# A change to a kernel

A Trainium2 kernel in raw Bass. Each change is traced through the code before it is run; then its result is given, and at the end why.

## The inputs

From the reference program:

~~~python
kernel_name = 'mk_seq_preln_d2_jaxref_r8_3d6d4e'
~~~

The reference program's inputs, by name, type and shape:

~~~text
L0_attn_x: float32 [1, 2048, 128]
L0_attn_w_qkv: float32 [384, 128]
L0_attn_w_proj: float32 [128, 128]
L0_attn_q_norm_w: float32 [8]
L0_attn_k_norm_w: float32 [8]
L0_ffn_w_freq_real: float32 [128, 128]
L0_ffn_w_freq_imag: float32 [128, 128]
L0_ffn_bias: float32 [128]
L1_attn_Wq: float32 [128, 128]
L1_attn_bq: float32 [128]
L1_attn_Wk: float32 [128, 128]
L1_attn_bk: float32 [128]
L1_attn_Wv: float32 [128, 128]
L1_attn_bv: float32 [128]
L1_attn_Wo: float32 [128, 128]
L1_attn_bo: float32 [128]
L1_attn_stdp: float32 [16]
L1_ffn_Wq: float32 [128, 2560]
L1_ffn_Wkv: float32 [128, 5120]
L1_ffn_Ws: float32 [128, 40]
L1_ffn_Wd: float32 [128, 40]
L1_ffn_Wo: float32 [64, 640]
~~~

## The kernel

This version passes the check below. Parts that the changes do not touch are left out, as marked.

~~~python
from contextlib import ExitStack
import numpy as np
import concourse.bass as bass
from concourse import mybir
F32 = mybir.dt.float32
F32R = mybir.dt.float32r
BF16 = mybir.dt.bfloat16
ALU = mybir.AluOpType
ACT = mybir.ActivationFunctionType
AX = mybir.AxisListType
P = 128
T = 2048
NT = T // P
D = 128
CH = 512
NC = T // CH
TPC = CH // P
H0, D0 = 16, 8
GH = 4
NG = H0 // GH
H1, E1, D1 = 8, 5, 64
TOP = 3
LN_EPS = 1e-5
RMS_EPS = 1e-6
NEG = -1e30
NP0, NP1 = 6, 5
NS = 2
M1 = NT // 2
U1 = NC * M1
ACC = 6
RING = (4, 5, 7)
MAX0 = (-1.5, 6.0, 21.0, 44.0)
PROJ1 = (2.05, 20.5)
STAGE1 = (2.2, 3.0, 3.7)
SHARE = 704
MAX1 = 1.6
def preparation0():
    out, late = [], None
    for g in range(NG):
# ... lines 40 to 46 left out
        for c in range(NC):
            if c + 1 < NC:
                out.append((("q", g, c + 1), 1))
            if c + 2 < NC:
                out.append((("k", g, c + 2), 1))
            items = []
            for i in range(TPC):
                for b in range(c + 1):
                    n = min(GH, TPC // (i + 1)) if b == c else 1
                    items += [(("max", g, c, i, b, h, n), 1) for h in range(0, GH, n)]
            if late:
                items.insert(5, (late, 1))
            out += items + [(("m", g, c), 0.5)]
            late = ("q2", g, c)
    return out + [(late, 1)]
def preparation1():
    out = []
    for h in range(H1):
        u = U1 * h
        out.append((u - U1 - 4, ("w", h)))
        start, step = u - U1 + PROJ1[0], (PROJ1[1] - PROJ1[0]) / NT
        for n in range(NT):
            if h == 0 and n == 0:
                out.append((start, ("gates",)))
            out += [(start + step * (n + j / 3), ("proj", h, n, j)) for j in range(3)]
        for c in range(NC):
            end = start + step * TPC * (c + 1)
            out += [(end + STAGE1[0], ("hi", h, c)), (end + STAGE1[1], ("lo", h, c))]
            out += [(end + STAGE1[2] + 0.3 * w, ("t", h, c, w)) for w in range(3)]
        for c in range(NC):
            end = u + M1 * c - MAX1
            start = end - M1 if c > 1 else u - MAX1 + 0.4 if c else u - U1 + PROJ1[1] + STAGE1[2] + 0.9
            items = [("max", h, TPC * c + i, b) for i in range(TPC) for b in range(NC)]
            out += [(start + (end - start) * k / len(items), item) for k, item in enumerate(items)]
            out += [(end, ("m", h, c)), (end + 1, ("q2", h, c))]
    return sorted(out, key=lambda p: p[0])
def paced(preparation, units):
    places = {("q2", 0, c): MAX0[c] for c in range(NC)}
    places |= {("q2", g, NC - 1): units * g + MAX0[-1] for g in range(1, NG)}
    at, knots, costs = 0.0, [(0.0, -30.0)], []
    for step, cost in preparation:
        if step in places:
            knots.append((at, places[step]))
        costs.append(at)
        at += cost
    return [(float(np.interp(a, *zip(*knots))), step) for a, (step, _) in zip(costs, preparation)]
def merge(preparation, units, foreground):
    seq, i = [], 0
    for u in range(2 * units):
        while i < len(preparation) and preparation[i][0] < u / 2:
            seq.append(preparation[i][1])
            i += 1
        seq += foreground(u // 2, u % 2)
    assert i == len(preparation)
    return seq
class Ring:
    def __init__(self, seq, by_dve, by_act):
        self.turn, self.read, self.by_act, self.order = {}, {}, by_act, []
        counts = {True: 0, False: 0}
        for step in seq:
            if step[0] in by_dve + by_act:
                a = step[0] in by_act
                counts[a] += 1
                self.turn[step], self.read[step] = len(self.order), counts[a]
                self.order.append(step)
    def bank(self, step):
        return RING[self.turn[step] % len(RING)]
def build(nc, A):
    ctx = ExitStack()
    with ctx:
        def sem(name):
            return ctx.enter_context(nc.semaphore(name))
        def sbuf(stack, name, shape, dt=F32):
            return stack.enter_context(nc.sbuf_tensor(name, shape, dt))
        ps = ctx.enter_context(nc.psum_tensor("ps", [P, 8, CH], F32))
# ... lines 122 to 128 left out
        power = sbuf(ctx, "power", [P, TPC])
# ... lines 130 to 139 left out
        bd = sbuf(ctx, "bd", [P, 2, D])
        bsum = sbuf(ctx, "bsum", [P, H0])
        lden = sbuf(ctx, "lden", [P, 2, TPC, H0])
        l0 = ExitStack()
        s0 = lambda name, shape, dt=F32: sbuf(l0, name, shape, dt)
        identb = s0("identb", [P, P], BF16)
        masksb = s0("masksb", [P, 2, P], BF16)
        wqkv = s0("wqkv", [P, 3 * D])
        wproj = s0("wproj", [P, D])
        normw = s0("normw", [P, 2, D0])
        rope = s0("rope", [P, NT, 2, D0 // 2])
        mix = s0("mix", [P, P])
        bias0 = s0("bias0", [P, D])
        ms = s0("ms", [P, NT, 2 * H0])
        mxp = s0("mxp", [P, TPC, GH, NC])
# ... lines 155 to 159 left out
        qT = s0("qT", [P, 2, T], F32R)
        early = ExitStack()
        se = lambda name, shape, dt=F32: sbuf(early, name, shape, dt)
        masks = se("masks", [P, 2, P])
# ... lines 164 to 172 left out
        lt = sbuf(linear, "lt", [P, 2, 2, CH])
# ... lines 174 to 176 left out
        qkv = s0("qkv", [P, NT, 3 * D])
        linear = ExitStack()
        qfT = sbuf(linear, "qfT", [P, T])
        kf = sbuf(linear, "kf", [P, NT, D])
        vf = sbuf(linear, "vf", [P, NT, D + 2])
        linear.close()
        kM0 = s0("kM0", [P, GH, T], F32R)
        rotating = ExitStack()
        tmp = sbuf(rotating, "tmp", [P, NT, 2 * H0, D0])
        rotating.close()
        kM1 = s0("kM1", [P, GH, T], F32R)
        kM = (kM0, kM1)
        l0.close()
        l1 = ExitStack()
        s1 = lambda name, shape, dt=F32: sbuf(l1, name, shape, dt)
        z = s1("z", [P, NT, E1, D1])
        xh = s1("xh", [P, T], F32R)
        xl = s1("xl", [P, T], F32R)
# ... lines 195 to 234 left out
        s_pconst = sem("s_pconst")
# ... lines 236 to 251 left out
        s_turn0 = sem("s_turn0")
        s_read0d = sem("s_read0d")
        s_read0a = sem("s_read0a")
        s_turn1 = sem("s_turn1")
        s_read1d = sem("s_read1d")
        s_read1a = sem("s_read1a")
        s_m = sem("s_m")
        s_sc = sem("s_sc")
        s_exp = sem("s_exp")
        s_av = sem("s_av")
        s_oT = sem("s_oT")
        s_pj = sem("s_pj")
        s_res = sem("s_res")
# ... lines 265 to 308 left out
        def foreground1(u, half):
            if half == 0:
                return [("S", u)] if u < U1 * H1 else []
            seq = []
            if 0 <= u - 2 < U1 * H1:
                seq += [("V", u - 2), ("D", u - 2)]
                if (u - 1) % M1 == 0:
                    seq.append(("O", (u - 1) // M1 - 1))
            if 0 <= u - 4 < U1 * H1 and (u - 3) % M1 == 0:
                seq.append(("F", (u - 3) // M1 - 1))
            return seq
# ... lines 320 to 334 left out
        SEQ0 = merge(by_place(paced(preparation0(), 2 * N0) + after0), 2 * N0 * NG + 36, foreground0)
        NORM = {step: i for i, step in enumerate(
            [s for s in SEQ0 if s[0] in ("sd", "sd2")] + [("sd3", c) for c in range(NC)])}
        assert [s for s in SEQ0 if s[0] in ("pj", "mix")] == [
            ({"sd": "pj", "sd2": "mix"}[s[0]], s[1]) for s in NORM if s[0] != "sd3"]
        SEQ1 = merge(by_place(preparation1() + after1), U1 * H1 + 16, foreground1)
        ring0 = Ring(SEQ0, ("max", "F", "pj", "mix", "lin"), ("k", "q", "q2", "at", "lt", "lt2"))
        ring1 = Ring(SEQ1, ("proj", "max", "F", "y"), ("t", "q2", "zt"))
        def wait_read(eng, ring, step):
            a, d = (s_read0a, s_read0d) if ring is ring0 else (s_read1a, s_read1d)
            eng.wait_ge(a if step[0] in ring.by_act else d, ring.read[step])
        def wait_turn(eng, ring, step):
            eng.wait_ge(s_turn0 if ring is ring0 else s_turn1, ring.turn[step] + 1)
        def diag(c, jt):
            return max(0, P * (jt - TPC * c))
        def wait_experts(eng, m):
            if m < NT and m % 2:
                eng.wait_ge(s_gaddv, (m + 1) // 2)
            else:
                eng.wait_ge(s_gadd, m // 2 + 1 if m < NT else m - NT // 2 + 1)
        PAIRS = {r: slice((r - 1) * (2 * E1 - r) // 2, r * (2 * E1 - r - 1) // 2) for r in range(1, E1)}
        def ranks(eng, order_after, a):
# ... lines 357 to 369 left out
        def heads(i, hs):
            n = hs.stop - hs.start
            hh = slice(H0 * i + hs.start, H0 * i + hs.stop)
            a = qkv[:, :, 0:2 * D].rearrange("p n (h d) -> p n h d", d=D0)[:, :, hh, :]
            w = normw[:, i, :].unsqueeze(1).unsqueeze(1).to_broadcast([P, NT, n, D0])
            cos, sin = (rope[:, :, r, :].unsqueeze(2).to_broadcast([P, NT, n, D0 // 2]) for r in range(2))
            return a, ms[:, :, hh], tmp[:, :, hh, :], w, cos, sin
        def norm_and_rotate(eng, order_after, hs):
            half = D0 // 2
            parts = [heads(i, hs) for i in range(2)]
            for a, m, t, w, cos, sin in parts:
                ins = eng.tensor_tensor(a, a, m.unsqueeze(3).to_broadcast(list(a.shape)), ALU.mult)
            order_after(ins)
            for a, m, t, w, cos, sin in parts:
                ins = eng.tensor_tensor(a, a, w, ALU.mult)
            order_after(ins)
            for a, m, t, w, cos, sin in parts:
                eng.tensor_tensor(t[:, :, :, 0:half], a[:, :, :, 0:half], sin, ALU.mult)
                ins = eng.tensor_tensor(t[:, :, :, half:D0], a[:, :, :, half:D0], sin, ALU.mult)
            order_after(ins)
            for a, m, t, w, cos, sin in parts:
                eng.tensor_tensor(a[:, :, :, 0:half], a[:, :, :, 0:half], cos, ALU.mult)
                ins = eng.tensor_tensor(a[:, :, :, half:D0], a[:, :, :, half:D0], cos, ALU.mult)
            order_after(ins)
            for a, m, t, w, cos, sin in parts:
                eng.tensor_tensor(a[:, :, :, 0:half], a[:, :, :, 0:half], t[:, :, :, half:D0], ALU.subtract)
                ins = eng.tensor_tensor(a[:, :, :, half:D0], a[:, :, :, half:D0], t[:, :, :, 0:half], ALU.add)
            return ins
# ... lines 398 to 440 left out
        def _(pe):
            def transpose_tiles(src, ready, count):
                for c in range(NC):
                    pe.wait_ge(ready, count(c))
                    for i in range(TPC):
                        n = TPC * c + i
                        mm = pe.transpose(ps[:, c, P * i:P * (i + 1)], src[:, n, :], ident[:])
                    mm.then_inc(s_tp, 1)
            pe.wait_ge(s_load, 16 * 12)
            transpose_tiles(xn, s_xn, lambda c: c + 1)
            for n in range(NT):
# ... lines 452 to 454 left out
                pe.matmul(ps[:, 4 + n % 4, 0:3 * D], xnT[:, P * n:P * (n + 1)], wqkv[:],
                          start=True, stop=True).then_inc(s_qkv, 1)
            pe.wait_ge(s_qkvev, NT)
            pe.wait_ge(s_const, 1)
            pe.matmul(ps[:, 0, 0:P], wfreq[:, 0, :], dft[:, 0, :], start=True, stop=False)
            pe.matmul(ps[:, 0, 0:P], wfreq[:, 1, :], dft[:, 1, :], start=False, stop=True)
            pe.matmul(ps[:, 1, 0:P], wfreq[:, 1, :], dft[:, 0, :], start=True, stop=False)
            pe.matmul(ps[:, 1, 0:P], wfreq[:, 0, :], ndft[:], start=False, stop=True).then_inc(s_mixw, 1)
            pe.wait_ge(s_mixc, 1)
            pe.matmul(ps[:, 2, 0:P], ab[:, 0, :], dft[:, 0, :], start=True, stop=False)
            pe.matmul(ps[:, 2, 0:P], ab[:, 1, :], ndft[:], start=False, stop=True).then_inc(s_mixw, 1)
            pe.wait_ge(s_mixc, 2)
            def take(ring, step):
                turn = ring.turn[step]
                if turn >= len(RING):
                    wait_read(pe, ring, ring.order[turn - len(RING)])
                return ring.bank(step)
            def chunk_transposes(ring, step, src, rows=P):
                b = take(ring, step)
                for i in range(TPC):
                    mm = pe.transpose(ps[0:rows, b, P * i:P * (i + 1)], src(i), ident[:])
                return mm
            for step in SEQ0:
                kind = step[0]
                if kind == "k":
                    _, g, c = step
                    pe.wait_ge(s_stagek, g + 1)
                    chunk_transposes(ring0, step, lambda i: stagek[:, TPC * c + i, :, :].rearrange(
                        "p h r -> p (h r)")).then_inc(s_turn0, 1)
                elif kind in ("q", "q2"):
                    _, g, c = step
                    pe.wait_ge(s_stageq, g + 1)
                    if kind == "q2":
                        pe.wait_ge(s_m, NC * g + c + 1)
                    chunk_transposes(ring0, step, lambda i: stageq[:, TPC * c + i, :, :].rearrange(
                        "p h r -> p (h r)")).then_inc(s_turn0, 1)
                elif kind == "max":
                    _, g, c, i, b, h, n = step
                    bank = take(ring0, step)
                    wait_read(pe, ring0, ("q", g, c))
                    wait_read(pe, ring0, ("k", g, b))
                    w = P * (i + 1) if b == c else CH
                    for a in range(n):
                        it = TPC * c + i
                        mm = pe.matmul(ps[:, bank, w * a:w * (a + 1)], qT[:, g % 2, P * it:P * (it + 1)],
                                       kM[g % 2][:, h + a, CH * b:CH * b + w], start=True, stop=b < c)
                        if b == c:
                            mm = pe.matmul(ps[:, bank, w * (a + 1) - P:w * (a + 1)], identb[:], masksb[:, 0, :],
                                           start=False, stop=True)
                    mm.then_inc(s_turn0, 1)
                elif kind == "S":
                    u = step[1]
                    g, (c, jt) = u // (2 * N0), STEPS0[u // 2 % N0]
                    off = diag(c, jt)
                    if u >= NS:
                        pe.wait_ge(s_exp, u - NS + 1)
                    wait_read(pe, ring0, ("q2", g, c))
                    wait_read(pe, ring0, ("k", g, c))
                    for i in range(2):
                        h = 2 * (u % 2) + i
                        b = 2 * (u % NS) + i
                        mm = pe.matmul(ps[:, b, off:CH], kM[g % 2][:, h, P * jt:P * (jt + 1)],
                                       qT[:, g % 2, CH * c + off:CH * (c + 1)], start=True, stop=jt < TPC * c)
                        if jt >= TPC * c:
                            mm = pe.matmul(ps[:, b, off:off + P], identb[:], masksb[:, 1, :], start=False, stop=True)
                    mm.then_inc(s_sc, 1)
                elif kind == "V":
                    k = step[1]
                    g, (c, jt) = k // N0, STEPS0[k % N0]
                    off = diag(c, jt)
                    pe.wait_ge(s_stagev, g + 1)
                    pe.wait_ge(s_exp, 2 * k + 2)
                    if jt == 0 and g * NC + c:
                        pe.wait_ge(s_oT, g * NC + c)
# ... lines 529 to 534 left out
                elif kind == "F":
# ... lines 536 to 538 left out
                    chunk_transposes(ring0, step,
                                     lambda i: oT[:, m % 2, P * i:P * (i + 1)]).then_inc(s_turn0, 1)
                elif kind in ("at", "lt", "lt2"):
                    c = step[1]
                    if kind == "at":
                        wait_read(pe, ring0, ("F", NG - 1, c))
                    else:
                        pe.wait_ge(s_xn, NC + NORM["sd" if kind == "lt" else "sd2", c] + 1)
                    chunk_transposes(ring0, step, lambda i: xn[:, TPC * c + i, :]).then_inc(s_turn0, 1)
                elif kind == "lin":
                    i = step[1]
                    b = take(ring0, step)
                    wait_read(pe, ring0, ("lt2", i // 3))
                    pe.wait_ge(s_load1, 16 * 16)
                    if i % 3 == 0:
# ... lines 554 to 576 left out
            def numerators(c):
                if c >= 1:
                    pe.wait_ge(s_lden, c)
                for i in range(TPC):
                    n = TPC * c + i
                    pe.matmul(ps[:, c, P * i:P * (i + 1)], qfT[:, P * n:P * (n + 1)], bd[:, 0, :],
                              start=True, stop=True)
                    mm = pe.matmul(ps[:, 5, H0 * i:H0 * (i + 1)], qfT[:, P * n:P * (n + 1)], bsum[:],
                                   start=True, stop=True)
                mm.then_inc(s_lin, 1)
# ... lines 587 to 599 left out
            def transposes3(c):
                pe.wait_ge(s_xn, NC + NORM["sd3", c] + 1)
                for i in range(TPC):
                    mm = pe.transpose(ps[:, c, P * i:P * (i + 1)], xn[:, TPC * c + i, :], ident[:])
                mm.then_inc(s_tp, 1)
            def logits(c):
                pe.wait_ge(s_xnT, NC + c + 1)
                for i in range(TPC):
                    n = TPC * c + i
                    mm = pe.matmul(ps[:, 4 + c, 80 * i:80 * (i + 1)], xnT[:, P * n:P * (n + 1)],
                                   wgate[:, :, :].rearrange("p a f -> p (a f)"), start=True, stop=True)
                mm.then_inc(s_g1, 1)
# ... lines 612 to 708 left out
        def _(act):
# ... lines 710 to 712 left out
            for c in range(NC):
                act.wait_ge(s_tp, c + 1)
                nc.scalar.activation(xnT[:, CH * c:CH * (c + 1)], ps[:, c, :], ACT.Copy).then_inc(s_xnT, 1)
            for n in range(NT):
                act.wait_ge(s_qkv, n + 1)
                nc.scalar.activation(qkv[:, n, :], ps[:, 4 + n % 4, 0:3 * D], ACT.Copy).then_inc(s_qkvev, 1)
            act.wait_ge(s_ms, 1)
            nc.scalar.activation(msg[:, :, :, 0:GH], msg[:, :, :, 0:GH], ACT.Sqrt, bias=eps[:, 1:2],
                                 scale=1.0 / D0).then_inc(s_rms, 1)
            act.wait_ge(s_mixw, 1)
            nc.scalar.activation(ab[:], ps[:, 0:2, 0:P], ACT.Copy).then_inc(s_mixc, 1)
            act.wait_ge(s_mixw, 2)
            nc.scalar.activation(mix[:], ps[:, 2, 0:P], ACT.Copy, scale=1.0 / D).then_inc(s_mixc, 1)
            act.wait_ge(s_load1, 16 * 16)
            nc.scalar.activation(stdp[:, 1, :], stdp[:, 0, :], ACT.Exp, scale=-1.0).then_inc(s_lina, 1)
            act.wait_ge(s_pconst, 1)
            for step in SEQ0:
                kind = step[0]
                if kind in ("k", "q", "q2"):
                    _, g, c = step
                    wait_turn(act, ring0, step)
                    if g >= 2:
                        act.wait_ge(s_sc, 2 * N0 * (g - 1))
                    b = ring0.bank(step)
                    if kind == "k":
                        if g == 1:
                            act.wait_ge(s_pconst, 2)
                        for h in range(GH):
                            rows = slice(32 * h, 32 * h + 32)
                            ins = nc.scalar.activation(kM[g % 2][rows, h, CH * c:CH * (c + 1)], ps[rows, b, :],
                                                       ACT.Copy)
                        ins.then_inc(s_read0a, 1)
                    else:
                        nc.scalar.activation(qT[:, g % 2, CH * c:CH * (c + 1)], ps[:, b, :],
                                             ACT.Copy).then_inc(s_read0a, 1)
                elif kind == "S":
                    u = step[1]
                    off = diag(*STEPS0[u // 2 % N0])
                    act.wait_ge(s_sc, u + 1)
                    if u >= NP0:
                        act.wait_ge(s_av, (u - NP0) // 2 + 1)
                    b = 2 * (u % NS)
                    nc.scalar.activation(pbuf0[:, u % NP0, :, off:CH], ps[:, b:b + 2, off:CH], ACT.Exp,
                                         scale=float(D0) ** -0.5).then_inc(s_exp, 1)
                elif kind == "O":
                    _, g, c = step
                    m = g * NC + c
                    act.wait_ge(s_av, N0 * g + LAST0[c])
                    if m >= 2:
                        wait_turn(act, ring0, ("F", (m - 2) // NC, (m - 2) % NC))
                    nc.scalar.activation(oT[:, m % 2, :], ps[:, ACC, :], ACT.Copy).then_inc(s_oT, 1)
                elif step == ("rest", 0):
                    act.wait_ge(s_ms, 2)
                    nc.scalar.activation(msg[:, :, :, GH:], msg[:, :, :, GH:], ACT.Sqrt, bias=eps[:, 1:2],
                                         scale=1.0 / D0).then_inc(s_rms, 1)
                elif kind in ("at", "lt", "lt2"):
                    c = step[1]
                    wait_turn(act, ring0, step)
                    nc.scalar.activation(xnT[:, CH * c:CH * (c + 1)], ps[:, ring0.bank(step), :],
                                         ACT.Copy).then_inc(s_read0a, 1)
                elif kind == "ex":
                    i = step[1]
                    if i % 3 == 0:
                        wait_read(act, ring0, ("lin", i))
                    else:
                        act.wait_ge(s_lq, i - i // 3)
                    w = 2 * D if i % 3 else CH
                    nc.scalar.activation(lt[:, i % 2, 0, 0:w], lt[:, i % 2, 0, 0:w], ACT.Exp).then_inc(s_lina, 1)
            def tokens(c):
                act.wait_ge(s_tp, NC + c + 1)
                q = slice(CH * c, CH * (c + 1))
                nc.scalar.activation(xh[:, q], ps[:, c, :], ACT.Copy)
                nc.scalar.activation(xnT[:, q], ps[:, c, :], ACT.Copy).then_inc(s_xnT, 1)
            for c in range(NC + 1):
                if c < NC:
                    act.wait_ge(s_at, c + 1)
                    nc.scalar.activation(aT[:, CH * c:CH * (c + 1)], ps[:, c, :], ACT.Copy).then_inc(s_aT, 1)
                if c >= 3:
                    tokens(c - 3)
# ... lines 792 to 799 left out
            for step in SEQ1:
# ... lines 801 to 844 left out
                elif kind == "zt":
# ... lines 846 to 850 left out
                    nc.scalar.activation(zT[:, n % 2, 0:2, :].rearrange("p a t -> p (a t)"), ps[:, b, 0:2 * P],
                                         ACT.Copy)
                    nc.scalar.activation(zT[0:64, n % 2, 2, :], ps[0:64, b, 2 * P:3 * P], ACT.Copy).then_inc(s_read1a, 1)
        @block.vector
        def _(dve):
            v = nc.vector
            order = [0]
            def link(ins):
                order[0] += 1
                ins.then_inc(s_dve, 1)
                dve.wait_ge(s_dve, order[0])
            def statistics(first, count):
                for n in range(first, first + count):
                    ins = v.bn_stats(stats[:, n, :], x[:, n, :])
                link(ins)
                for n in range(first, first + count):
                    ins = v.bn_aggr(meanvar[:, n, :], stats[:, n, :])
                ins.then_inc(s_mv, 1)
            def norm(first, count):
                for n in range(first, first + count):
                    ins = v.tensor_scalar(xn[:, n, :], x[:, n, :], meanvar[:, n, 0:1], rstd[:, n:n + 1],
                                          ALU.subtract, ALU.mult)
                    if n % TPC == TPC - 1:
                        ins.then_inc(s_xn, 1)
# ... lines 875 to 877 left out
            dve.wait_ge(s_load, 16 * 12)
            statistics(0, NT)
            dve.wait_ge(s_std, 1)
            link(v.reciprocal(rstd[:], std[:]))
            norm(0, NT)
            v.tensor_copy(identb[:], ident[:])
            v.tensor_copy(masksb[:], masks[:])
            v.tensor_scalar(ndft[:], dft[:, 1, :], -1.0, None, ALU.mult).then_inc(s_const, 1)
            dve.wait_ge(s_qkvev, NT)
            def squares(hs):
                for i in range(2):
                    a, _, t, _, _, _ = heads(i, hs)
                    ins = v.tensor_tensor(t, a, a, ALU.mult)
                link(ins)
                for i in range(2):
                    _, m, t, _, _, _ = heads(i, hs)
                    ins = v.tensor_reduce(m, t, AX.X, ALU.add)
                ins.then_inc(s_ms, 1)
# ... lines 896 to 901 left out
            link(norm_and_rotate(v, link, first))
            dve.wait_ge(s_pconst, 1)
            for step in SEQ0:
                kind = step[0]
# ... lines 906 to 923 left out
                elif kind == "stageq":
                    g = step[1]
                    if g:
                        wait_turn(dve, ring0, ("q2", g - 1, NC - 1))
                    gq = qkv[:, :, 32 * g:32 * (g + 1)].rearrange("p n (h d) -> p n h d", d=D0)
                    v.tensor_copy(stageq[:, :, :, 2 * D0:3 * D0].bitcast(F32R), gq)
                    v.tensor_copy(stageq[:, :, :, 0:D0].bitcast(F32R), gq)
                    link(v.memset(stageq[:, :, :, 24:25], 0.0))
                    v.tensor_tensor(stageq[:, :, :, D0:2 * D0], gq, stageq[:, :, :, 0:D0],
                                    ALU.subtract).then_inc(s_stageq, 1)
                elif kind == "max":
                    _, g, c, i, b, h, n = step
                    wait_turn(dve, ring0, step)
                    w = P * (i + 1) if b == c else CH
                    v.tensor_reduce(mxp[:, i, h:h + n, b],
                                    ps[:, ring0.bank(step), 0:w * n].rearrange("p (h k) -> p h k", h=n),
                                    AX.X, ALU.max).then_inc(s_read0d, 1)
                    last = step
                elif kind == "m":
                    _, g, c = step
                    wait_read(dve, ring0, last)
                    if g or c:
                        dve.wait_ge(s_m, NC * g + c)
                    link(v.tensor_reduce(mx[:], mxp[:, :, :, 0:c + 1], AX.X, ALU.max))
                    v.tensor_scalar(stageq[:, TPC * c:TPC * (c + 1), :, 24:25].bitcast(F32R), mx[:].unsqueeze(3),
                                    -1.0, None, ALU.mult).then_inc(s_m, 1)
                elif kind == "F":
                    _, g, c = step
                    wait_turn(dve, ring0, step)
                    if g or c:
                        wait_read(dve, ring0, ("F", g, c - 1) if c else ("F", g - 1, NC - 1))
                    o = ps[:, ring0.bank(step), :].rearrange("p (n h r) -> p n h r", n=TPC, h=GH)
                    link(v.reciprocal(rden[:].unsqueeze(3), o[:, :, :, D0:D0 + 1]))
                    dst = xn[:, TPC * c:TPC * (c + 1), 32 * g:32 * (g + 1)].rearrange("p n (h d) -> p n h d", d=D0)
                    v.tensor_tensor(dst, o[:, :, :, 0:D0], rden[:].unsqueeze(3).to_broadcast([P, TPC, GH, D0]),
                                    ALU.mult).then_inc(s_read0d, 1)
                elif kind in ("pj", "mix"):
                    c = step[1]
                    xc = x[:, TPC * c:TPC * (c + 1), :]
                    wait_turn(dve, ring0, step)
                    v.tensor_tensor(xc, ps[:, ring0.bank(step), :].rearrange("p (n d) -> p n d", n=TPC), xc,
                                    ALU.add).then_inc(s_read0d, 1)
                    wait_read(dve, ring0, step)
                    if kind == "mix":
# ... lines 968 to 971 left out
                elif kind in ("ln", "ln2"):
                    c = step[1]
                    wait_read(dve, ring0, ("at" if kind == "ln" else "lt", c))
                    dve.wait_ge(s_rstd, NORM["sd" + kind[2:], c] + 1)
                    norm(TPC * c, TPC)
# ... lines 977 to 1026 left out
            def quotients(c):
                dve.wait_ge(s_lin, 2 + c)
                ld = lden[:, c % 2]
                v.tensor_scalar(ld, ps[:, 5, 0:TPC * H0].rearrange("p (n h) -> p n h", n=TPC), 1e-6, None,
                                ALU.add).then_inc(s_lden, 1)
                dve.wait_ge(s_lden, c + 1)
                link(v.reciprocal(ld, ld))
                v.tensor_tensor(a_n[:, TPC * c:TPC * (c + 1), :].rearrange("p n (h d) -> p n h d", d=D0),
                                ps[:, c, :].rearrange("p (n h d) -> p n h d", n=TPC, h=H0),
                                ld.unsqueeze(3).to_broadcast([P, TPC, H0, D0]), ALU.mult).then_inc(s_lind, 1)
            def residual(c):
                dve.wait_ge(s_pj, c + 1)
                xc = x[:, TPC * c:TPC * (c + 1), :]
                ins = v.tensor_tensor(xc, ps[:, 6 + c % 2, :].rearrange("p (n d) -> p n d", n=TPC), xc, ALU.add)
                ins.then_inc(s_res, 1)
                dve.wait_ge(s_res, NC + c + 1)
                link(v.tensor_tensor(xc, xc, blin[:, 2, :].unsqueeze(1).to_broadcast([P, TPC, D]), ALU.add))
                statistics(TPC * c, TPC)
# ... lines 1045 to 1152 left out
        def _(pool):
            g_ = nc.gpsimd
            order = [0]
            def link(ins):
                order[0] += 1
                ins.then_inc(s_pool, 1)
                pool.wait_ge(s_pool, order[0])
            g_.memset(stageq[:, :, :, 24:32], 0.0)
            g_.memset(stagek[:, :, :, 24:25], 1.0)
            g_.memset(stagek[:, :, :, 25:32], 0.0)
            g_.memset(stagev[:, :, :, :, D0:D0 + 1].rearrange("p b n h r -> p (b n h) r"), 1.0)
            g_.memset(stagev[:, :, :, :, D0 + 1:32].rearrange("p b n h r -> p (b n h) r"), 0.0)
            g_.memset(power[:], -0.5)
            g_.memset(kM0[:].bitcast(F32), 0.0).then_inc(s_pconst, 1)
            pool.wait_ge(s_pconst, 1)
            pool.wait_ge(s_qkvev, NT)
            def deviation(step):
                tiles = slice(TPC * step[1], TPC * (step[1] + 1))
                pool.wait_ge(s_mv, 2 + NORM[step])
                link(g_.tensor_scalar(rstd[:, tiles], meanvar[:, tiles, 1], LN_EPS, None, ALU.add))
                g_.tensor_tensor(rstd[:, tiles], rstd[:, tiles], power[:], ALU.pow).then_inc(s_rstd, 1)
            for step in SEQ0:
                if step == ("rest", 1):
                    pool.wait_ge(s_ms, 3)
                    norm_and_rotate(g_, link, rest).then_inc(s_roped, 1)
                    pool.wait_ge(s_roped, 1)
                    g_.memset(kM1[:].bitcast(F32), 0.0).then_inc(s_pconst, 1)
                    pool.wait_ge(s_pconst, 2)
                elif step[0] == "stagek":
                    g = step[1]
                    if g >= 2:
                        pool.wait_ge(s_av, N0 * (g - 1))
                    gv = qkv[:, :, 2 * D + 32 * g:2 * D + 32 * (g + 1)].rearrange("p n (h d) -> p n h d", d=D0)
                    g_.tensor_copy(stagev[:, g % 2, :, :, 0:D0], gv).then_inc(s_stagev, 1)
                    pool.wait_ge(s_stagev, g + 1)
                elif step[0] in ("sd", "sd2"):
                    deviation(step)
            for c in range(NC):
                deviation(("sd3", c))
            for c in range(NC):
                pool.wait_ge(s_xnT, NC + c + 1)
                q = slice(CH * c, CH * (c + 1))
                g_.tensor_tensor(xl[:, q], xnT[:, q], xh[:, q].bitcast(F32), ALU.subtract).then_inc(s_xl, 1)
            pool.wait_ge(s_xl, NC)
            pool.wait_ge(s_g2, NC)
            pool.wait_ge(s_sig, 1)
            ranks(g_, link, 0).then_inc(s_rank, 1)
            link(g_.memset(z[:], 0.0))
            for step in SEQ1:
                if step[0] == "proj" and step[3] == 2:
                    _, h, n, _j = step
                    m = NT * h + n
                    if m < NT and m % 2:
                        continue
                    wait_read(pool, ring1, step)
                    if h and n == 0:
                        pool.wait_ge(s_st1, NC * h)
                    if h >= 2 and n == 0:
                        pool.wait_ge(s_av1, U1 * (h - 1))
                    t = gt[:, m % 2]
                    link(g_.tensor_tensor(gs[:], t[:, :, 0:2, :], t[:, :, 2:4, :], ALU.add))
# ... lines 1214 to 1245 left out
_INPUTS = {
# ... lines 1247 to 1251 left out
_TRANSPOSED = {"wqkvT": "L0_attn_w_qkv", "wprojT": "L0_attn_w_proj", "lWq": "L1_attn_Wq", "lWk": "L1_attn_Wk",
# ... lines 1253 to 1267 left out
def kernel(**inputs):
# ... lines 1269 to 1277 left out
    aps = {k: nc.dram_tensor(f"in_{k}", a.shape, mybir.dt.from_np(a.dtype), kind="ExternalInput").ap()
           for k, a in arrays.items()}
    aps["out"] = nc.dram_tensor("out_0", (T, D), F32, kind="ExternalOutput").ap()
# ... lines 1281 to 1284 left out
~~~

## The check

Each version is built for the chip and then run in the instruction-level simulator with its race detector on. The run must end, and the outputs must be finite and agree with the reference within bounds. A version can fail by a data race, a semaphore race, a deadlock, NaN or inf, wrong values, a read of memory that it has not written, or a refusal by the build. The simulator fills memory that was never written with NaN and refuses most reads of bytes that still belong to an earlier tile. The race detector takes semaphore waits and drains, with what follows from them, as order. Queue order serves between TensorE's matmuls and transposes, except in the row-tile case below; on another engine it does not order a compute instruction's write after an earlier compute instruction's read, whatever the distance. It also counts as data races, when nothing orders them, two engines on one PSUM bank and 32-partition quadrant, reads included; two matmuls from different row tiles of one tiling mode into one bank and quadrant; and two Pool instructions in which different Q7 cores both read or both write the same 16 partitions, the cores being counted from each operand's start partition. A wait on an engine's compute instruction covers its earlier compute instructions. Most reads of SBUF or PSUM bytes last written under another tensor's name are refused, padding included.

## Change 1, to the kernel above

~~~diff
--- before.py
+++ after.py
@@ -28,7 +28,10 @@
 M1 = NT // 2
 U1 = NC * M1
 ACC = 6
-RING = (4, 5, 7)
+SIDE0 = (7,)
+RING1 = (4, 5, 7)
+PAIRS0 = 3
+SEGMENTS = {1: ((0, 0), (1, P)), 2: ((2, 0),), 3: ((3, 0),)}
 MAX0 = (-1.5, 6.0, 21.0, 44.0)
 PROJ1 = (2.05, 20.5)
 STAGE1 = (2.2, 3.0, 3.7)
@@ -50,10 +53,9 @@
             if c + 2 < NC:
                 out.append((("k", g, c + 2), 1))
             items = []
-            for i in range(TPC):
-                for b in range(c + 1):
-                    n = min(GH, TPC // (i + 1)) if b == c else 1
-                    items += [(("max", g, c, i, b, h, n), 1) for h in range(0, GH, n)]
+            for b in range(c + 1):
+                for i in range(b == c, TPC):
+                    items += [(("max", g, c, hp, b, i), 1) for hp in range(GH // 2)]
             if late:
                 items.insert(5, (late, 1))
             out += items + [(("m", g, c), 0.5)]
@@ -100,8 +102,8 @@
     assert i == len(preparation)
     return seq
 class Ring:
-    def __init__(self, seq, by_dve, by_act):
-        self.turn, self.read, self.by_act, self.order = {}, {}, by_act, []
+    def __init__(self, seq, by_dve, by_act, banks):
+        self.turn, self.read, self.by_act, self.order, self.banks = {}, {}, by_act, [], banks
         counts = {True: 0, False: 0}
         for step in seq:
             if step[0] in by_dve + by_act:
@@ -110,7 +112,14 @@
                 self.turn[step], self.read[step] = len(self.order), counts[a]
                 self.order.append(step)
     def bank(self, step):
-        return RING[self.turn[step] % len(RING)]
+        return self.banks[self.turn[step] % len(self.banks)]
+class Pairs:
+    def __init__(self, seq):
+        self.order = [s for s in seq if s[0] in ("S", "max")]
+        self.turn = {s: i for i, s in enumerate(self.order)}
+        self.maxes = {s: i for i, s in enumerate(s for s in self.order if s[0] == "max")}
+    def bank(self, step):
+        return 2 * (self.turn[step] % PAIRS0)
 def build(nc, A):
     ctx = ExitStack()
     with ctx:
@@ -143,7 +152,7 @@
         l0 = ExitStack()
         s0 = lambda name, shape, dt=F32: sbuf(l0, name, shape, dt)
         identb = s0("identb", [P, P], BF16)
-        masksb = s0("masksb", [P, 2, P], BF16)
+        masksb = s0("masksb", [P, 3, P], BF16)
         wqkv = s0("wqkv", [P, 3 * D])
         wproj = s0("wproj", [P, D])
         normw = s0("normw", [P, 2, D0])
@@ -180,12 +189,8 @@
         kf = sbuf(linear, "kf", [P, NT, D])
         vf = sbuf(linear, "vf", [P, NT, D + 2])
         linear.close()
-        kM0 = s0("kM0", [P, GH, T], F32R)
-        rotating = ExitStack()
-        tmp = sbuf(rotating, "tmp", [P, NT, 2 * H0, D0])
-        rotating.close()
-        kM1 = s0("kM1", [P, GH, T], F32R)
-        kM = (kM0, kM1)
+        kT = s0("kT", [P, 2, T], F32R)
+        tmp = s0("tmp", [P, NT, 2 * H0, D0])
         l0.close()
         l1 = ExitStack()
         s1 = lambda name, shape, dt=F32: sbuf(l1, name, shape, dt)
@@ -255,6 +260,8 @@
         s_turn1 = sem("s_turn1")
         s_read1d = sem("s_read1d")
         s_read1a = sem("s_read1a")
+        s_pair0 = sem("s_pair0")
+        s_max0 = sem("s_max0")
         s_m = sem("s_m")
         s_sc = sem("s_sc")
         s_exp = sem("s_exp")
@@ -338,8 +345,9 @@
         assert [s for s in SEQ0 if s[0] in ("pj", "mix")] == [
             ({"sd": "pj", "sd2": "mix"}[s[0]], s[1]) for s in NORM if s[0] != "sd3"]
         SEQ1 = merge(by_place(preparation1() + after1), U1 * H1 + 16, foreground1)
-        ring0 = Ring(SEQ0, ("max", "F", "pj", "mix", "lin"), ("k", "q", "q2", "at", "lt", "lt2"))
-        ring1 = Ring(SEQ1, ("proj", "max", "F", "y"), ("t", "q2", "zt"))
+        ring0 = Ring(SEQ0, ("F", "pj", "mix", "lin"), ("k", "q", "q2", "at", "lt", "lt2"), SIDE0)
+        pairs0 = Pairs(SEQ0)
+        ring1 = Ring(SEQ1, ("proj", "max", "F", "y"), ("t", "q2", "zt"), RING1)
         def wait_read(eng, ring, step):
             a, d = (s_read0a, s_read0d) if ring is ring0 else (s_read1a, s_read1d)
             eng.wait_ge(a if step[0] in ring.by_act else d, ring.read[step])
@@ -466,9 +474,18 @@
             pe.wait_ge(s_mixc, 2)
             def take(ring, step):
                 turn = ring.turn[step]
-                if turn >= len(RING):
-                    wait_read(pe, ring, ring.order[turn - len(RING)])
+                if turn >= len(ring.banks):
+                    wait_read(pe, ring, ring.order[turn - len(ring.banks)])
                 return ring.bank(step)
+            def take_pair(step):
+                turn = pairs0.turn[step]
+                if turn >= PAIRS0:
+                    before = pairs0.order[turn - PAIRS0]
+                    if before[0] == "S":
+                        pe.wait_ge(s_exp, before[1] + 1)
+                    else:
+                        pe.wait_ge(s_max0, pairs0.maxes[before] + 1)
+                return pairs0.bank(step)
             def chunk_transposes(ring, step, src, rows=P):
                 b = take(ring, step)
                 for i in range(TPC):
@@ -489,34 +506,40 @@
                     chunk_transposes(ring0, step, lambda i: stageq[:, TPC * c + i, :, :].rearrange(
                         "p h r -> p (h r)")).then_inc(s_turn0, 1)
                 elif kind == "max":
-                    _, g, c, i, b, h, n = step
-                    bank = take(ring0, step)
+                    _, g, c, hp, b, i = step
+                    bank = take_pair(step)
                     wait_read(pe, ring0, ("q", g, c))
                     wait_read(pe, ring0, ("k", g, b))
-                    w = P * (i + 1) if b == c else CH
-                    for a in range(n):
-                        it = TPC * c + i
-                        mm = pe.matmul(ps[:, bank, w * a:w * (a + 1)], qT[:, g % 2, P * it:P * (it + 1)],
-                                       kM[g % 2][:, h + a, CH * b:CH * b + w], start=True, stop=b < c)
-                        if b == c:
-                            mm = pe.matmul(ps[:, bank, w * (a + 1) - P:w * (a + 1)], identb[:], masksb[:, 0, :],
-                                           start=False, stop=True)
-                    mm.then_inc(s_turn0, 1)
+                    for t, at in SEGMENTS[i] if b == c else ((i, 0),):
+                        it = TPC * c + t
+                        w = P * (t + 1) if b == c else CH
+                        for a in range(2):
+                            rows = slice(32 * (2 * hp + a), 32 * (2 * hp + a) + 32)
+                            mm = pe.matmul(ps[:, bank + a, at:at + w], qT[rows, g % 2, P * it:P * (it + 1)],
+                                           kT[rows, g % 2, CH * b:CH * b + w], start=at == 0, stop=b < c,
+                                           tile_position=(rows.start, 0), skip_group_check=b == c)
+                    if b == c:
+                        for a in range(2):
+                            for t, at in SEGMENTS[i]:
+                                mm = pe.matmul(ps[:, bank + a, at + P * t:at + P * (t + 1)], identb[:],
+                                               masksb[:, 1, :], start=False, stop=True, skip_group_check=True)
+                    mm.then_inc(s_pair0, 1)
                 elif kind == "S":
                     u = step[1]
                     g, (c, jt) = u // (2 * N0), STEPS0[u // 2 % N0]
                     off = diag(c, jt)
-                    if u >= NS:
-                        pe.wait_ge(s_exp, u - NS + 1)
+                    bank = take_pair(step)
                     wait_read(pe, ring0, ("q2", g, c))
                     wait_read(pe, ring0, ("k", g, c))
                     for i in range(2):
-                        h = 2 * (u % 2) + i
-                        b = 2 * (u % NS) + i
-                        mm = pe.matmul(ps[:, b, off:CH], kM[g % 2][:, h, P * jt:P * (jt + 1)],
-                                       qT[:, g % 2, CH * c + off:CH * (c + 1)], start=True, stop=jt < TPC * c)
-                        if jt >= TPC * c:
-                            mm = pe.matmul(ps[:, b, off:off + P], identb[:], masksb[:, 1, :], start=False, stop=True)
+                        rows = slice(32 * (2 * (u % 2) + i), 32 * (2 * (u % 2) + i) + 32)
+                        mm = pe.matmul(ps[:, bank + i, off:CH], kT[rows, g % 2, P * jt:P * (jt + 1)],
+                                       qT[rows, g % 2, CH * c + off:CH * (c + 1)], start=True, stop=jt < TPC * c,
+                                       tile_position=(rows.start, 0))
+                    if jt >= TPC * c:
+                        for i in range(2):
+                            mm = pe.matmul(ps[:, bank + i, off:off + P], identb[:], masksb[:, 0, :],
+                                           start=False, stop=True)
                     mm.then_inc(s_sc, 1)
                 elif kind == "V":
                     k = step[1]
@@ -735,13 +758,8 @@
                         act.wait_ge(s_sc, 2 * N0 * (g - 1))
                     b = ring0.bank(step)
                     if kind == "k":
-                        if g == 1:
-                            act.wait_ge(s_pconst, 2)
-                        for h in range(GH):
-                            rows = slice(32 * h, 32 * h + 32)
-                            ins = nc.scalar.activation(kM[g % 2][rows, h, CH * c:CH * (c + 1)], ps[rows, b, :],
-                                                       ACT.Copy)
-                        ins.then_inc(s_read0a, 1)
+                        nc.scalar.activation(kT[:, g % 2, CH * c:CH * (c + 1)], ps[:, b, :],
+                                             ACT.Copy).then_inc(s_read0a, 1)
                     else:
                         nc.scalar.activation(qT[:, g % 2, CH * c:CH * (c + 1)], ps[:, b, :],
                                              ACT.Copy).then_inc(s_read0a, 1)
@@ -751,7 +769,7 @@
                     act.wait_ge(s_sc, u + 1)
                     if u >= NP0:
                         act.wait_ge(s_av, (u - NP0) // 2 + 1)
-                    b = 2 * (u % NS)
+                    b = pairs0.bank(step)
                     nc.scalar.activation(pbuf0[:, u % NP0, :, off:CH], ps[:, b:b + 2, off:CH], ACT.Exp,
                                          scale=float(D0) ** -0.5).then_inc(s_exp, 1)
                 elif kind == "O":
@@ -881,7 +899,8 @@
             link(v.reciprocal(rstd[:], std[:]))
             norm(0, NT)
             v.tensor_copy(identb[:], ident[:])
-            v.tensor_copy(masksb[:], masks[:])
+            v.tensor_copy(masksb[:, 0, :], masks[:, 1, :])
+            v.tensor_copy(masksb[:, 1, :], masks[:, 0, :])
             v.tensor_scalar(ndft[:], dft[:, 1, :], -1.0, None, ALU.mult).then_inc(s_const, 1)
             dve.wait_ge(s_qkvev, NT)
             def squares(hs):
@@ -932,16 +951,18 @@
                     v.tensor_tensor(stageq[:, :, :, D0:2 * D0], gq, stageq[:, :, :, 0:D0],
                                     ALU.subtract).then_inc(s_stageq, 1)
                 elif kind == "max":
-                    _, g, c, i, b, h, n = step
-                    wait_turn(dve, ring0, step)
-                    w = P * (i + 1) if b == c else CH
-                    v.tensor_reduce(mxp[:, i, h:h + n, b],
-                                    ps[:, ring0.bank(step), 0:w * n].rearrange("p (h k) -> p h k", h=n),
-                                    AX.X, ALU.max).then_inc(s_read0d, 1)
+                    _, g, c, hp, b, i = step
+                    dve.wait_ge(s_pair0, pairs0.maxes[step] + 1)
+                    bank = pairs0.bank(step)
+                    for t, at in SEGMENTS[i] if b == c else ((i, 0),):
+                        w = P * (t + 1) if b == c else CH
+                        ins = v.tensor_reduce(mxp[:, t, 2 * hp:2 * hp + 2, b], ps[:, bank:bank + 2, at:at + w],
+                                              AX.X, ALU.max)
+                    ins.then_inc(s_max0, 1)
                     last = step
                 elif kind == "m":
                     _, g, c = step
-                    wait_read(dve, ring0, last)
+                    dve.wait_ge(s_max0, pairs0.maxes[last] + 1)
                     if g or c:
                         dve.wait_ge(s_m, NC * g + c)
                     link(v.tensor_reduce(mx[:], mxp[:, :, :, 0:c + 1], AX.X, ALU.max))
@@ -1162,8 +1183,7 @@
             g_.memset(stagek[:, :, :, 25:32], 0.0)
             g_.memset(stagev[:, :, :, :, D0:D0 + 1].rearrange("p b n h r -> p (b n h) r"), 1.0)
             g_.memset(stagev[:, :, :, :, D0 + 1:32].rearrange("p b n h r -> p (b n h) r"), 0.0)
-            g_.memset(power[:], -0.5)
-            g_.memset(kM0[:].bitcast(F32), 0.0).then_inc(s_pconst, 1)
+            g_.memset(power[:], -0.5).then_inc(s_pconst, 1)
             pool.wait_ge(s_pconst, 1)
             pool.wait_ge(s_qkvev, NT)
             def deviation(step):
@@ -1176,8 +1196,6 @@
                     pool.wait_ge(s_ms, 3)
                     norm_and_rotate(g_, link, rest).then_inc(s_roped, 1)
                     pool.wait_ge(s_roped, 1)
-                    g_.memset(kM1[:].bitcast(F32), 0.0).then_inc(s_pconst, 1)
-                    pool.wait_ge(s_pconst, 2)
                 elif step[0] == "stagek":
                     g = step[1]
                     if g >= 2:
~~~

### Trace

1. The diff in order.
- Constants: `RING` becomes `SIDE0 = (7,)` for layer 0 and `RING1` for layer 1; `PAIRS0 = 3`; `SEGMENTS` is new.
- `preparation0`: max items become (g, c, hp, b, i).
- `Ring` takes its banks; `Pairs` rotates S and max over banks 0-5.
- `masksb` becomes [P,3,P].
- `kM0`, `kM1` and the rotating `tmp` become `kT` [P,2,T] and a plain `tmp`.
- Semaphores `s_pair0` and `s_max0` are added.
- PE: `take_pair`; max and S become 32-row tiles.
- ACT: one copy to `kT`; exp reads the pair bank.
- DVE: swapped mask copies, two-bank reductions.
- Pool: the kM memsets and the second `s_pconst` increment are removed.

2. Max coverage. For c=0, b=0, `range(b == c, TPC)` gives i=1,2,3, and two hp give 6 items. For c=1 there are 8 + 6 items; for c=3, 24 + 6. Diagonal i=1 covers t=0 at columns 0:128 and t=1 at 128:384; i=2 covers 0:384; i=3 covers 0:512. Every `mxp[:, t, h, b]` with b ≤ c is written before `m` reads it, and `m` waits on `pairs0.maxes[last] + 1`. The next write of `mxp` follows `link(v.tensor_reduce(mx...))`, which waits. Closed.

3. Does the second segment accumulate on stale data? `start=at==0`: t=0 starts in each of bank and bank+1, clearing the whole bank's bits on all quadrants. The t=1 matmul at column 128 has start False, finds clear bits and overwrites. Mask matmuls then add at 0:128 and 256:384, the last P columns of each segment. The Trainium skill's PSUM page describes this idiom, with disjoint columns. Closed.

4. Are the masks swapped consistently? `masksb[:,0]` now holds masks 1 and S reads 0; `masksb[:,1]` holds masks 0 and max reads 1. Slot 2 is never written, and no printed line reads it. Closed.

5. Row tiles. In max, head 2hp+a uses rows 32(2hp+a) and bank+a; in S, head 2(u%2)+i goes to bank+i. So the two row tiles of a step never share a bank, and both segments of one bank use one row tile. The mask matmul is full height, another tiling mode. A later step in that pair passes `take_pair`, which waits for the exp or the reduction. Both operands use the same `rows`, starting at 0, 32, 64 or 96, the legal starts. The last matmul's increment covers the earlier one, since matmuls complete in order.

6. Does the contraction keep its value? `kM` held one head's 32 rows and zeros elsewhere, so full height equalled the 32-row product. `kT` rows 32h to 32h+31 are the same transposed stage rows. Pool fills columns 24:32 first, and ACT and DVE wait `s_pconst` 1, now on the `power` memset, the last one. The removed second increment had one printed outside wait, `act.wait_ge(s_pconst, 2)`, also removed. Closed on the printed lines.

7. Banks. Pairs use 0-5, `ACC` 6, the ring 7. Setup used 0-7, but PE has waited `s_qkvev` NT and `s_mixc` 2. Turns 0,1,2 take banks 0,2,4 without a wait; turn 3 waits turn 0; a middle max after S u waits `s_exp` u+1. The consumers wait `s_sc` or `s_pair0`. DVE, ACT and PE therefore meet on no bank inside the loop. The bank of the state accumulation is in lines left out.

8. Deadlock? A ring of one bank makes PE wait for the previous ring step's reader, which is earlier in the same `SEQ0`. Exp u waits for V number (u-6)//2, so that V must precede the waiting step in PE order. `foreground0` is left out, but a `pbuf0` of six units needs a lag within that range. No cycle is shown.

9. WAR on `qT` and `kT`. For g=2, ACT waits `s_sc >= 2*N0*1`, so S of group 0 is done, and its earlier max matmuls are covered. For q2, PE waits `s_m`. Closed within these names.

10. Who else owns the bytes of `kT`? `linear.close()` comes just before it, so `kT` starts where `qfT` starts. Per partition: `qfT` is 2048·4 = 8192 bytes, at 0 to 8191. `kf` is 16·128·4 = 8192, at 8192 to 16383. `vf` is 16·130·4 = 8320, at 16384 to 24703. `kT[:,0]` is 0 to 8191, `kT[:,1]` is 8192 to 16383, and `tmp` is 16384 to 32767.
Before, `kM0` alone was 4·2048·4 = 32768 bytes, so all three linear tensors lay under `kM0`, used only for groups 0 and 2. Group 3 lived in `kM1`, apart. Now `kf` lies exactly on `kT[:,1]`, the keys of group 3. `vf` lies on `tmp`, finished after `s_roped`, and `qfT` on the even groups.

11. Can `kf` be written while group 3 still reads? STEPS0 has 4+8+12+16 = 40 steps if it covers the causal chunks. Group 3 then owns S units 240 to 319, and chunk 3 starts at 288. The chain for chunk 0 is F(3,0), at, pj, sd, ln, lt, mix, sd2, ln2, lt2, lin, and its printed waits are per chunk: `wait_read(pe, ring0, ("F", NG - 1, c))` and `wait_read(pe, ring0, ("lt2", i // 3))`. None waits for the last S. F(3,0) comes near unit 250, and the stream ends 36 units after the last S, about one chain's length. By that pace lin of chunk 0 falls near 280.
`kf` tiles 0-3 occupy `kT[:,1,0:512]`, which S of chunk 3 reads at jt 0..3, units 288 to 295. No printed wait holds the `kf` write until those reads, nor the reads after the write. The exact places in `after0` and the lines that write `kf` are left out, so the overlap is likely and not certain. If lin of each chunk falls late, PE order through lin protects the reads already issued.

12. Weighing. Masks, segments, row tiles, bank rotation and counts close. The fault that stays open is `kf` on the keys of group 3, where the old layout kept the linear tensors on a buffer free after group 2. If lin overlaps group 3, the first failure is an unordered SBUF write against S's read of `kT`; where a later ring wait happens to order them, the read is refused as another tensor's bytes. The forecast is a data race, with a real chance of passing if the hidden placement keeps lin behind the last reads.

Verdict before the run: it fails with a data race (chance of passing: 45 in 100).

### Result

The version read memory that it had not written, or went out of bounds.

~~~text
RuntimeError: Attempt to read data for sbuf tensor kT (id: 58) accessed memory that's potentially conflicting with
  - kf (line 129, 
~~~

## Trying a fix

Steps 10 and 11 found this fault: the refused read of `kT` (id 58) meets `kf`, which covers `kT[:,1]`. "line 129" belongs to `kf`; the rest is cut. `kT` must start beyond all three linear tensors, which stay in place to keep their overlap with layer 1.

~~~diff
--- before.py
+++ after.py
@@ -190,6 +190,7 @@
         vf = sbuf(linear, "vf", [P, NT, D + 2])
         linear.close()
+        tmp = s0("tmp", [P, NT, 2 * H0, D0])
+        s0("under_vf", [P, NT, D + 2])
         kT = s0("kT", [P, 2, T], F32R)
-        tmp = s0("tmp", [P, NT, 2 * H0, D0])
         l0.close()
         l1 = ExitStack()
~~~

`tmp` now covers the 16384 bytes of `qfT` and `kf`, the unused spacer the 8320 of `vf`, and `kT` spans 24704 to 41087, apart from every linear tensor. The region stays below the former 65536 bytes. `tmp` is finished before group 3. Left-out layer 1 writes could still meet `kT`, and the bank change could hide a race after the loop, but a pass is likelier. Chance of passing: 75 in 100.

The patched version passed the check.

The pass bears out the layout fault as the cause of the refusal; the patched version was not run on a chip. The patch cures it: `kT` starts past `vf`, and no wait is added. The try said that `kT` must start beyond all three linear tensors, which asks for too much: only the plane of groups 1 and 3 had to leave them, since the plane of groups 0 and 2 could lie under them as `kM0` did. It gives up 8320 bytes per partition to a spacer and keeps every part of the change. That `qfT`, `kf` and `vf` must stay in place for layer 1 is a guess at left-out lines, which the run did not test.

## Why change 1 failed

The deciding rule comes from the stated check: most reads of bytes last written under another tensor's name are refused. Before the change `kM0` lay over the linear tensors and group 3 used `kM1`, so its keys were apart. The reader is likely an S or max matmul of group 3. On a chip a matmul of group 3 that reads those bytes after the `kf` write would take `kf` values as keys, giving wrong scores (not run).

The trace in hindsight. Step 10 found the overlap, and step 11 placed `lin` early by a pace that rests on left-out lines; step 12 failed by calling "an unordered SBUF write" the first failure and making the refused read the exception. The printed ring code leaves room for the other outcome. With `SIDE0 = (7,)`, `take` makes PE run `wait_read(pe, ring, ring.order[turn - len(ring.banks)])` before every later ring step, so the next one waits for the `lin` reader. The lines that write `kf` are left out, but if the engine of that reader writes it, S reads behind a later such wait are ordered after the write. Step 11's "nor the reads after the write" had passed over that wait.

In the other direction, a reader that waits for the turn of `lin` follows every S matmul queued before it, because a wait on an engine's compute instruction covers its earlier compute instructions. Step 11 admitted that half ("PE order through lin protects the reads already issued") and step 12 dropped it. Bytes overwritten in order under another tensor's name give, for most reads, a refused read, not a race. The byte sums of step 10 and the unit counts of step 11 hold on recount. The patched version showed no second fault.

To carry over. When a change shrinks or moves a buffer that shared its space with a closed stack whose tensors are used later, lay out both in bytes and check that every plane under the later tensors is dead when they are written. Then follow the semaphores between writer and reader to tell a race from an ordered read of overwritten bytes.
